# A change to a kernel

A Trainium2 kernel in raw Bass. Each change is traced through the code before it is run; then its result is given, and at the end why.

## The inputs

From the reference program:

~~~python
kernel_name = 'mk_gnn_resnorm_d4_gnn_r8_9f510f'
~~~

The reference program's inputs, by name, type and shape:

~~~text
x: float32 [6250, 128]
src: int32 [106250]
dst: int32 [106250]
edge_type_16: int32 [106250]
edge_type_8: int32 [106250]
L0_gnn_W1: float32 [16, 128, 128]
L0_gnn_root1: float32 [128, 128]
L0_gnn_b1: float32 [128]
L0_gnn_W2: float32 [16, 128, 128]
L0_gnn_root2: float32 [128, 128]
L0_gnn_b2: float32 [128]
L1_gnn_lin_w: float32 [128, 128]
L1_gnn_att_src: float32 [1, 8, 16]
L1_gnn_att_dst: float32 [1, 8, 16]
L1_gnn_gat_bias: float32 [128]
L1_gnn_proj_w: float32 [128, 128]
L1_gnn_proj_b: float32 [128]
L1_gnn_ln_gamma: float32 [128]
L1_gnn_ln_beta: float32 [128]
L2_gnn_basis_w: float32 [8, 128, 128]
L2_gnn_w_comp: float32 [8, 8]
L2_gnn_loop_w: float32 [128, 128]
L2_gnn_bias: float32 [128]
L2_gnn_res_w: float32 [128, 128]
L2_gnn_res_b: float32 [128]
L2_gnn_bn_gamma: float32 [128]
L2_gnn_bn_beta: float32 [128]
L3_gnn_W1_l: float32 [128, 128]
L3_gnn_W1_r: float32 [128, 128]
L3_gnn_b1: float32 [128]
L3_gnn_W2_l: float32 [128, 128]
L3_gnn_W2_r: float32 [128, 128]
L3_gnn_b2: float32 [128]
~~~

## The kernel

This version passes the check below. Parts that the changes do not touch are left out, as marked.

~~~python
import concourse.bass as bass
from concourse import mybir
from contextlib import ExitStack
FP32 = mybir.dt.float32
BF16 = mybir.dt.bfloat16
INT32 = mybir.dt.int32
ALU = mybir.AluOpType
ACT = mybir.ActivationFunctionType
AXIS = mybir.AxisListType
P = 128
NODES = 6250
EDGES = 106250
R16, R8 = 16, 8
HEADS = 8
HD = P // HEADS
# ... lines 16 to 22 left out
G = 8
# ... lines 24 to 46 left out
def mid(ap, n):
    return ap.unsqueeze(1).to_broadcast([ap.shape[0], n, ap.shape[1]])
def last(ap, n):
    return ap.unsqueeze(2).to_broadcast([ap.shape[0], ap.shape[1], n])
def build(nc, a, out):
    ctx = ExitStack()
    with ctx:
# ... lines 54 to 145 left out
        TH = G * HEADS
        SLOTS = 2 * G
        MW_COLS = P + 2 * HEADS
# ... lines 149 to 152 left out
        MW = of_tout(2 * G * MW_COLS).rearrange("p (b j f) -> p b j f", b=2, j=G)
# ... lines 154 to 158 left out
        SPARE = sb("SPARE", [P, 8 * P + 112])
# ... lines 160 to 165 left out
        PEN = of_h(TH, 2 * (P + 1)).rearrange("p (b e) -> p b e", b=2)
        scans = of_h(TH, 4 * P)
        seg_max, local_max, from_before, all_max = (scans[:, n * P:(n + 1) * P] for n in range(4))
        Z = of_h(P, 2 * 4 * TH).rearrange("p (b n x) -> p b n x", b=2, n=4)
# ... lines 170 to 181 left out
        RE = sb("RE", [HEADS, 1])
        V = sb("V", [TH, G, 2])
        ENDM = sb("ENDM", [TH, 2])
        LOOSE = sb("LOOSE", [TH, 2, G])
        jmask = sb("jmask", [TH, G])
        hsel64 = sb("hsel64", [TH, HEADS])
        sel64 = sb("sel64", [HEADS, TH])
        sel128 = SPARE[0:HEADS, 3 * P:4 * P]
        sel16 = sb("sel16", [HEADS, 2 * HEADS])
        one = sb("one", [P, 1])
        unused = sb("unused", [1, 2])
        RS = sb("RS", [P, 2])
        ZD = SPARE[:, 4 * P:5 * P].rearrange("p (t x) -> p t x", t=2)
# ... lines 195 to 284 left out
        PS = ctx.enter_context(nc.psum_tensor("PS", [P, 8, 512], FP32))
# ... lines 286 to 305 left out
        class Round:
            def __init__(self, name, kind, idx=None, table=None):
# ... lines 308 to 316 left out
                self.agg_free = sem(name + "_agg_free")
# ... lines 318 to 340 left out
        TWO = 2 * G
# ... lines 342 to 373 left out
        r_gat = Round("r_gat", "gat", idx1, t_gat)
# ... lines 375 to 430 left out
        chain_d, soft_d, ahead_d = sem("chain_d"), sem("soft_d"), sem("ahead_d")
        chain_p, xs_p, look_p, scale_p, acc_p = sem("chain_p"), sem("xs_p"), sem("look_p"), sem("scale_p"), sem("acc_p")
# ... lines 433 to 435 left out
        SOFT_D = ("diff", "rd", "own", "m", "rs", "sums", "aux")
# ... lines 437 to 441 left out
        def at(steps, k, step="all"):
            return (k + BEFORE) * len(steps) + (steps.index(step) + 1)
# ... lines 444 to 460 left out
        def meta_of(engine, k, at, n, most=NODES - 1):
# ... lines 462 to 487 left out
        def _(sp):
# ... lines 489 to 526 left out
            def windows(k, b, first):
# ... lines 528 to 530 left out
                for j in range(G):
                    sp.dma_start(WINDOWS[b][:, j * NEAR * R16:(j + 1) * NEAR * R16],
                                 one_over.rearrange("n r -> (n r)")[bass.ds(bases[j] * R16, NEAR * R16)].unsqueeze(0)
                                 .to_broadcast([P, NEAR * R16])).then_inc(win_in[b], 16)
# ... lines 535 to 560 left out
            def inputs_of(k, b):
                flag, base = meta_of(sp, k, 0, 2)
                sp.wait_ge(ahead_d, at(AHEAD_D, k - 2, "oht"))
                sp.dma_start(LROW[:, b, :], local_row[bass.ds(k * (G * P), G * P)].unsqueeze(0).to_broadcast([P, G * P]))\
# ... lines 565 to 575 left out
                sp.dma_start(SEG[:, b, :], seg_row.rearrange("t a -> (t a)")[bass.ds(k * SLOTS, SLOTS + 1)].unsqueeze(0)
                             .to_broadcast([HEADS, SLOTS + 1])).then_inc(pen_in[b], 16)
# ... lines 578 to 580 left out
            sp.wait_ge(r_gat.agg_free, TWO + TILES)
# ... lines 582 to 591 left out
            sp.dma_start(dense_place[:, :], span_row[0:1, :].to_broadcast([P, DENSE])).then_inc(span_in, 16)
# ... lines 593 to 627 left out
        def _(pool):
# ... lines 629 to 639 left out
            pool.iota(head_iota[:, :], [[HD, HEADS]], base=0, channel_multiplier=0, allow_small_or_imprecise_dtypes=True)
# ... lines 641 to 667 left out
            def gather_gat(r):
                pool.wait_ge(r.table.stored[0], 16 * r.table.stores)
                with pool.Fori(0, BATCHES // 4) as i:
                    for c in range(4):
                        k = 4 * i + c
                        pool.wait_ge(r.idx_staged, k + 1)
                        pool.wait_ge(soft_d, at(SOFT_D, k - 4, "m"))
# ... lines 675 to 696 left out
            gather_gat(r_gat)
            for t in STEPS:
                g = t
                if 0 <= g < GROUPS:
                    m, b = len(blocks_of(g)), g % 2
                    rows = XL[:, columns_of(g)].rearrange("p (n h c) -> p n h c", h=HEADS, c=HD)
                    pool.wait_ge(xl_in[xl_of(g)], 16)
                    pool.wait_ge(n1_d, AT_D["rec", g])
                    pool.tensor_tensor(rows, rows, OWN[b][:, 0:m, :].unsqueeze(3).to_broadcast([P, m, HEADS, HD]), ALU.mult)\
# ... lines 706 to 724 left out
        def _(act):
# ... lines 726 to 738 left out
            act.dma_start(wcomp[:, :], a["L2_gnn_w_comp"].rearrange("r b -> (r b)").unsqueeze(0)
                          .to_broadcast([P, R8 * R8])).then_inc(w_in, 16)
# ... lines 741 to 754 left out
            def mixed_round(m, rows, final):
                def stage(i, c):
                    act.copy(IDX[:, c, :], idx1[:, bass.ds(batch_of(i, c) * G, G)]).then_inc(mx_idx, 1)
                def step(i, c):
                    g = RING * i + c
                    if not isinstance(g, int) or g + 3 < SPARSE:
                        act.wait_ge(mx_sum, g * G + (m.g0 * G + TWO))
# ... lines 762 to 843 left out
                return stage, step
            def run_near(step, parts=((1, BATCHES // FOUR - 1),), ground=None):
                for c in range(FOUR):
                    step(0, c)
                for low, high in parts:
                    with act.Fori(low, high) as i:
                        for c in range(FOUR):
                            step(i, c)
                            if ground:
                                ground(i, c, low)
                for k in range(BATCHES - FOUR, BATCHES + 1):
                    step(k // FOUR, k % FOUR)
            for n, col in ((1, local), (3, key16), (5, start)):
                act.wait_ge(turn_ps, n + 1)
                act.copy(col[:, :], PS[:, 2 * (n % 4):2 * (n % 4) + 2, :].rearrange("p a n -> p (a n)")[:, 0:ROWB * P])\
                    .then_inc(turn_a, 1)
            stage, step = near_round(near_a)
            act.wait_ge(turn_sb, 1)
            for c in range(FOUR):
                stage(c, c)
            for n in range(N_XG):
                act.wait_ge(turn_ps, N_COLS + n + 1)
                w = min(512, XBLOCKS * P - 512 * n)
                act.copy(X[:, 512 * n:512 * n + w], PS[:, n % 8, 0:w]).then_inc(turn_a, 1)
            for c in range(CHUNKS):
                act.wait_ge(ground_ps, c + 1)
                act.activation(sums[:, c * CHUNK:(c + 1) * CHUNK], PS[:, c % 4, 0:CHUNK], ACT.Identity, bias=vec("L0_gnn_b1"))\
                    .then_inc(ground_sb, 1)
            for n in range(N_MATG):
                act.wait_ge(ground_ps, CHUNKS + n + 1)
                m = min(4, len(TURNED) - 4 * n)
                act.copy(turned[:, 4 * n:4 * n + m, :].rearrange("p q n -> p (q n)"), PS[:, n, 0:m * P]).then_inc(ground_sb, 1)
            act.wait_ge(ground_ps, CHUNKS + N_MATG + 1)
            act.copy(bias_rows[:, :, :].rearrange("o a f -> o (a f)"), PS[0:1, 3, 0:2 * P])
            act.copy(lin_cat[:, :], PS[:, 2, 0:P + 3 * HEADS]).then_inc(ground_sb, 1)
            act.wait_ge(over_out, 16)
            run_near(step)
            for g in range(GROUPS):
                act.wait_ge(h_ps, g + 1)
                act.activation(h_rows(g), PS[:, g % 4, 0:len(blocks_of(g)) * P], ACT.Relu).then_inc(h_made, 1)
            act.wait_ge(const_ps, 2)
            act.copy(CL[:, 0:P + 3 * HEADS], PS[:, 0, 0:P + 3 * HEADS])
            act.copy(CL[:, P + 3 * HEADS:], center_mat[:, :])
            act.copy(CPW, PS[:, 0, P + 3 * HEADS:2 * P + 3 * HEADS])
            act.copy(CGC, PS[:, 1, 0:P])
            act.copy(BC, PS[:, 1, P:2 * P])
            act.copy(PZ[:, 0:P], mat_t("L1_gnn_proj_w"))
            act.copy(ZC[:, 0:P], PS[:, 1, 2 * P:3 * P]).then_inc(const_sb, 1)
            act.wait_ge(const_ps, 3)
            act.copy(PZ[:, P:2 * P], PS[:, 2, 0:P])
            act.copy(ZC[:, P:2 * P], PS[:, 2, P:2 * P]).then_inc(const_sb, 1)
            stage, step = near_round(near_b)
            for c in range(FOUR):
                stage(c, c)
            act.wait_ge(h_stored, 16 * GROUPS)
            run_near(step)
            load_root(0)
            act.wait_ge(added, 2 * BATCHES)
            for g in range(GROUPS + 1):
                if g < GROUPS:
                    act.wait_ge(n0_ps, g + 1)
                    for n, q in enumerate(blocks_of(g)):
                        ins = act.activation(unread(q), n0_centered(g, n)[:, NL:], ACT.Square, accum_out=squares[:, q:q + 1])
                    ins.then_inc(n0_root, 1)
                    act.wait_ge(n0_root, 2 * g + 1)
                    here = slice(blocks_of(g)[0], blocks_of(g)[-1] + 1)
                    act.activation(root[:, here], squares[:, here], ACT.Sqrt, bias=eps[:, 0:1], scale=1.0 / P).then_inc(n0_root, 1)
                if g > 0:
                    act.wait_ge(n0_inv, g)
                    for n, q in enumerate(blocks_of(g - 1)):
                        ins = act.activation(lin_rows(g - 1)[:, n, :], n0_products(g - 1, n), ACT.Copy,
                                             scale=inv_root[:, q:q + 1])
                    ins.then_inc(n0_lin, 1)
            def acc_copy(k, b):
                act.wait_ge(acc_p, at(ONE, k))
# ... lines 919 to 924 stand in the diff
                act.activation(RE[:, :], RD[:, :], ACT.Exp).then_inc(soft_a, 1)
            def one_hot_gat(k, b):
                act.wait_ge(acc_p, at(ONE, k - 2))
                act.wait_ge(r_gat.agg_ready, (k - 1) * G + TWO)
                for j in range(G):
                    ins = act.activation(hot(b)[:, j, :], iota_f[:, :], ACT.Abs, bias=local[:, bass.ds(k * G + j, 1)], scale=-1.0)
                ins.then_inc(hot_gap, 1)
                act.wait_ge(hot_gap, k + 1)
                act.activation(OH[:, b, :], OH[:, b, :], ACT.Relu, bias=one[:, :], scale=-1.0).then_inc(hot_a, 1)
            def look_copy(k, b):
                act.wait_ge(look_p, at(ONE, k))
                look = PS[:, 6, 0:3 * NL * G].rearrange("p (j s h) -> p j s h", j=G, s=3)
                act.copy(Z[:, b, Z_LOOP:Z_ANY, :].rearrange("p n (j h) -> p j n h", h=HEADS),
                         look[:, :, 0, :].rearrange("p j (n h) -> p j n h", n=2)).then_inc(look_a, 1)
            def stage_gat(k, c):
                act.copy(IDX[:, c, :], r_gat.idx[:, bass.ds(k * G, G)]).then_inc(r_gat.idx_staged, 1)
            def slot(i, c):
                k, b = 4 * i + c, c % 2
                now = k if isinstance(i, int) else 4
                if 1 <= now <= BATCHES:
                    soften(k - 1, 1 - b)
                if now < BATCHES - 3:
                    stage_gat(k + 3, (c + 3) % 4)
                if now < BATCHES - 1:
                    look_copy(k + 1, 1 - b)
                if now < BATCHES:
                    one_hot_gat(k, b)
                if 1 <= now <= BATCHES:
                    acc_copy(k - 1, 1 - b)
            act.activation(RE[:, :], one[0:HEADS, :], ACT.Exp)
            act.wait_ge(gat_zeroed, 2)
            act.wait_ge(t_gat.stored[0], 16 * t_gat.stores)
            for c in range(3):
                stage_gat(c, c)
            look_copy(0, 0)
            for c in range(4):
                slot(0, c)
            with act.Fori(1, BATCHES // 4 - 1) as i:
                for c in range(4):
                    slot(i, c)
            for k in range(BATCHES - 4, BATCHES + 2):
                slot(k // 4, k % 4)
            load_root(1)
            for t in STEPS:
                g = t - 1
                if 0 <= g < GROUPS:
                    act.wait_ge(n1_p, AT_P["UT", g])
                    if g >= 2:
                        act.wait_ge(n1_p, AT_P["Z", g - 2])
                    w = len(blocks_of(g)) * P
                    act.activation(UT[g % 2][:, 0:w], PS[:, 4, 0:w], ACT.Identity, bias=vec("L1_gnn_gat_bias")).then_inc(n1_a, 1)
                g = t - 2
                if 0 <= g < GROUPS:
                    act.wait_ge(n1_d, AT_D["Z", g])
                    for n, q in enumerate(blocks_of(g)):
                        ins = act.activation(unread(q), ZB[g % 2][:, n, 0:P], ACT.Square, accum_out=squares[:, q:q + 1])
                    ins.then_inc(n1_a, 1)
                    act.wait_ge(n1_a, AT_A["sq", g])
                    here = slice(blocks_of(g)[0], blocks_of(g)[-1] + 1)
                    act.activation(root[:, here], squares[:, here], ACT.Sqrt, bias=eps[:, 0:1], scale=1.0 / P).then_inc(n1_a, 1)
                g = t - 3
                if 0 <= g < GROUPS:
                    act.wait_ge(n1_d, AT_D["y", g])
                    for n, q in enumerate(blocks_of(g)):
                        ins = act.activation(unread(q), X[:, q * P:(q + 1) * P], ACT.Square, accum_out=squares[:, q:q + 1])
                    ins.then_inc(n1_a, 1)
                    act.wait_ge(n1_a, AT_A["sq2", g])
                    here = slice(blocks_of(g)[0], blocks_of(g)[-1] + 1)
                    act.activation(root[:, here], squares[:, here], ACT.Sqrt, bias=eps[:, 0:1], scale=1.0 / P).then_inc(n1_a, 1)
            for g in range(GROUPS):
                act.wait_ge(begin_ps, g + 1)
                act.copy(XF[:, columns_of(g)], PS[:, g % 4, 0:len(blocks_of(g)) * P]).then_inc(begin_sb, 1)
            for g in range(GROUPS):
                act.wait_ge(begin_ps, GROUPS + g + 1)
                act.activation(sums[:, columns_of(g)], PS[:, 4 + g % 4, 0:len(blocks_of(g)) * P], ACT.Identity,
# ... lines 1000 to 1023 left out
        def _(pe):
            for n in (count.agg_ready, r_gat.agg_ready, mx_sum):
                pe.sem_inc(n, TWO)
# ... lines 1027 to 1029 left out
            for s in (xs_p, look_p, scale_p, acc_p):
# ... lines 1031 to 1066 left out
            def sum_tiles(r, k, b, ready, look=None, bank=None, flag=None):
# ... lines 1068 to 1072 left out
                with pe.If(flag > 0):
# ... lines 1074 to 1077 left out
                    pe.wait_ge(r.agg_free, k * G + G)
# ... lines 1079 to 1081 left out
                with pe.Else():
# ... lines 1083 to 1086 left out
                    for j in range(G):
                        pe.wait_ge(r.agg_free, k * G + (TWO + j))
# ... lines 1089 to 1100 left out
            def edges_done(r):
                return (r.agg_free, TWO + TILES)
# ... lines 1103 to 1214 left out
                            pe.wait_ge(added, K - 1)
                        nc.tensor.matmul(PS[:, 5, 0:P], MADE[1 - b][:, :], PLACED[1 - b][:, :], start=True, stop=True).then_inc(placed, 1)
                    for n in range(5, len(tiles)):
                        count_tile(i, c, n, tiles[n])
                for c in range(FOUR):
                    step(0, c)
                for low, high in parts:
                    with pe.Fori(low, high) as i:
                        for c in range(FOUR):
                            step(i, c)
                            if ground:
                                ground(i, c, low)
                for k in range(BATCHES - FOUR, BATCHES + 1):
                    step(k // FOUR, k % FOUR)
            near_round(near_a)
            pe.wait_ge(added, BATCHES)
            for g in range(GROUPS):
                if g >= 4:
                    pe.wait_ge(h_made, g - 3)
                for n, q in enumerate(blocks_of(g)):
                    ins = nc.tensor.transpose(PS[:, g % 4, n * P:(n + 1) * P], sums[:, q * P:(q + 1) * P], ident[:, :])
                ins.then_inc(h_ps, 1)
            for g in range(GROUPS):
                pe.wait_ge(h_relu, g + 1)
                if g >= 4:
                    pe.wait_ge(root_sb, g - 3)
                here = columns_of(g)
                nc.tensor.matmul(PS[:, 4 + g % 4, 0:here.stop - here.start], mat("L0_gnn_root2"), H[:, here],
                                 start=True, stop=True).then_inc(root_ps, 1)
            pe.wait_ge(root_sb, GROUPS)
            pe.wait_ge(h_made, GROUPS)
            pe.wait_ge(gc_made, 1)
            nc.tensor.matmul(PS[:, 0, 0:P + 3 * HEADS], center_mat[:, :], lin_cat[:, :], start=True, stop=True)
            nc.tensor.matmul(PS[:, 0, P + 3 * HEADS:2 * P + 3 * HEADS], center_mat[:, :], mat("L1_gnn_proj_w"),
                             start=True, stop=True).then_inc(const_ps, 1)
            nc.tensor.matmul(PS[:, 1, 0:P], center_mat[:, :], GC, start=True, stop=True)
            nc.tensor.matmul(PS[:, 1, P:2 * P], vec("L1_gnn_ln_beta").to_broadcast([P, P]), center_mat[:, :], start=True, stop=True)
            nc.tensor.matmul(PS[:, 1, 2 * P:3 * P], vec("L1_gnn_proj_b").to_broadcast([P, P]), center_mat[:, :],
                             start=True, stop=True).then_inc(const_ps, 1)
            pe.wait_ge(const_sb, 1)
            nc.tensor.matmul(PS[:, 2, 0:P], CPW, GC, start=True, stop=True)
            nc.tensor.matmul(PS[:, 2, P:2 * P], vec("L1_gnn_proj_b").to_broadcast([P, P]), CGC,
                             start=True, stop=True).then_inc(const_ps, 1)
            pe.wait_ge(const_sb, 2)
            pe.wait_ge(w2_in, 16)
            near_round(near_b)
            pe.wait_ge(added, 2 * BATCHES)
            for g in range(GROUPS):
                if g >= 2:
                    pe.wait_ge(n0_lin, g - 1)
                    pe.wait_ge(n0_x, g - 1)
                for n, q in enumerate(blocks_of(g)):
                    nc.tensor.matmul(n0_centered(g, n), sums[:, q * P:(q + 1) * P], CL[:, GATW:], start=True, stop=True)
                    ins = nc.tensor.matmul(n0_products(g, n), sums[:, q * P:(q + 1) * P], CL[:, 0:GATW], start=True, stop=True)
                ins.then_inc(n0_ps, 1)
            pe.wait_ge(n0_lin, GROUPS)
            pe.wait_ge(n0_x, GROUPS)
            def absorb(s, n):
                pe.wait_ge(s, n)
                pe.sem_inc(g_passed, 1)
            def transpose_logits(k, b):
                absorb(ahead_d, at(AHEAD_D, k, "any"))
                nc.tensor.transpose(PS[0:TH, 3, 0:P], Z[:, b, Z_ANY, :], ident[:, :]).then_inc(xs_p, 1)
            def look_up(k, c, at_i, flag):
                b = c % 2
                absorb(ahead_d, at(AHEAD_D, k, "oht"))
                absorb(g_in[b], at_i * (16 * G))
                def products(windows):
                    for j, window in enumerate(windows):
                        ins = nc.tensor.matmul(PS[:, 6, j * 3 * NL:(j + 1) * 3 * NL], OHT[:, j, :],
                                               AW[:, b, window, :, :].rearrange("p s h -> p (s h)"), start=True, stop=True)
                    ins.then_inc(look_p, 1)
                with pe.If(flag > 0):
                    products([0] * G)
                with pe.Else():
# ... lines 1290 to 1295 stand in the diff
                    nc.tensor.transpose(PS[0:2 * HEADS, 2, P:2 * P], ACC_OUT[:, P:MW_COLS], ident[:, :]).then_inc(r_gat.agg_ready, G)
                with pe.Else():
                    for j in range(G):
                        pe.wait_ge(r_gat.agg_free, k * G + (TWO + j))
                        nc.tensor.matmul(PS[:, 2, 0:P], MW[:, b, j, 0:P], hot(b)[:, j, :], start=True, stop=True)
                        nc.tensor.matmul(PS[0:2 * HEADS, 2, P:2 * P], MW[:, b, j, P:MW_COLS], hot(b)[:, j, :],
                                         start=True, stop=True).then_inc(r_gat.agg_ready, 1)
            def slot(i, c):
                k, b = 4 * i + c, c % 2
                now = k if isinstance(i, int) else 4
                if 2 <= now <= BATCHES + 1:
                    flag_total, = meta_of(pe, k - 2, 0, 1)
                if now < BATCHES - 1:
                    flag_next, = meta_of(pe, k + 1, 0, 1)
                if now < BATCHES:
                    absorb(chain_d, at(CHAIN_D, k, "ends"))
                    nc.tensor.matmul(PS[0:HEADS, 4, 0:SLOTS], hsel64[:, :], V[:, :, :].rearrange("p j a -> p (j a)"),
                                     start=True, stop=True).then_inc(chain_p, 1)
                if now < BATCHES - 1:
                    look_up(k + 1, (c + 1) % 4, 2 * i + ((c + 1) // 2 + 1), flag_next)
                if 2 <= now <= BATCHES + 1:
                    total(k - 2, b, flag_total)
                if now < BATCHES:
                    absorb(chain_d, at(CHAIN_D, k, "row_b"))
# ... lines 1320 to 1327 stand in the diff
                    for j in range(G):
                        ins = nc.tensor.matmul(PS[:, 1 - b, 0:MW_COLS], hot(1 - b)[:, j, :], MW[:, 1 - b, j, :],
                                               start=j == 0, stop=j == G - 1)
                    ins.then_inc(acc_p, 1)
                if now < BATCHES:
                    absorb(chain_d, at(CHAIN_D, k, "back"))
                    nc.tensor.transpose(PS[:, 5, 0:TH], all_max, ident[0:TH, 0:TH]).then_inc(chain_p, 1)
                if now < BATCHES - 1:
                    transpose_logits(k + 1, 1 - b)
            flag_first, = meta_of(pe, 0, 0, 1)
            look_up(0, 0, 1, flag_first)
            transpose_logits(0, 0)
            for c in range(4):
                slot(0, c)
            with pe.Fori(1, BATCHES // 4 - 1) as i:
                for c in range(4):
                    slot(i, c)
            for k in range(BATCHES - 4, BATCHES + 2):
                slot(k // 4, k % 4)
            pe.wait_ge(*edges_done(r_gat))
            for t in STEPS:
                g = t - 1
                if 0 <= g < GROUPS:
                    pe.wait_ge(n1_g, AT_G["U", g])
                    if g >= 1:
                        pe.wait_ge(n1_a, AT_A["UT", g - 1])
                    for n in range(len(blocks_of(g))):
                        ins = nc.tensor.transpose(PS[:, 4, n * P:(n + 1) * P], UB[g % 2][:, n * P:(n + 1) * P], ident[:, :])
                    ins.then_inc(n1_p, 1)
                g = t + 1
                if 0 <= g < GROUPS:
                    if g >= 2:
                        pe.wait_ge(n1_d, AT_D["U", g - 2])
                    for n, q in enumerate(blocks_of(g)):
                        here = slice(q * P, (q + 1) * P)
                        nc.tensor.matmul(PS[:, 2 + g % 2, n * 2 * HEADS:(n + 1) * 2 * HEADS], aux[0:2 * HEADS, here], den_sel[:, :],
                                         start=True, stop=True)
                        ins = nc.tensor.transpose(PS[:, g % 2, n * P:(n + 1) * P], sums[:, here], ident[:, :])
                    ins.then_inc(n1_p, 1)
                g = t - 1
                if 0 <= g < GROUPS:
                    pe.wait_ge(n1_a, AT_A["UT", g])
                    if g >= 1:
                        pe.wait_ge(n1_d, AT_D["Z", g - 1])
                    for n in range(len(blocks_of(g))):
                        ins = nc.tensor.matmul(PS[:, 5 + n // 2, n % 2 * 2 * P:(n % 2 + 1) * 2 * P], UT[g % 2][:, n * P:(n + 1) * P], PZ,
                                               start=True, stop=True)
                    ins.then_inc(n1_p, 1)
            for g in range(GROUPS):
                pe.wait_ge(n1_d, AT_D["x2", g])
                if g >= 4:
                    pe.wait_ge(begin_sb, g - 3)
                for n, q in enumerate(blocks_of(g)):
                    ins = nc.tensor.transpose(PS[:, g % 4, n * P:(n + 1) * P], X[:, q * P:(q + 1) * P], ident[:, :])
                ins.then_inc(begin_ps, 1)
            for g in range(GROUPS):
                pe.wait_ge(begin_sb, g + 1 if g < 4 else GROUPS + g - 3)
                here = columns_of(g)
                nc.tensor.matmul(PS[:, 4 + g % 4, 0:here.stop - here.start], mat("L2_gnn_loop_w"), XF[:, here],
                                 start=True, stop=True).then_inc(begin_ps, 1)
            pe.wait_ge(begin_sb, 2 * GROUPS)
            pe.wait_ge(pads, 1)
            pe.wait_ge(mixed, R8 * R8 + R8)
            def residual(i, c, low):
                if c == 0 and low == 1:
                    pe.wait_ge(res_act, i)
                    nc.tensor.matmul(PS[:, 7, 0:CHUNK], mat("L2_gnn_res_w"), XF[:, bass.ds((i - 1) * CHUNK, CHUNK)],
                                     start=True, stop=True).then_inc(res_pe, 1)
            def mixed_round(m):
                def products(bank, e, low, high):
                    for h in range(low, high):
                        ins = nc.tensor.matmul(PS[:, bank, 0:3 * P], NEIGH[e][:, h, 0:P], XS[:, h, :],
                                               start=h == 0, stop=h == XBLOCKS - 1)
                    return ins
# ... lines 1402 to 1448 left out
                def collect(i, c, flag):
                    g, b = RING * i + c, c % 2
                    with pe.If(flag > 0):
                        pe.wait_ge(mx_in[c], i * (16 * G) + (m.landed[c] + 16 * G))
                        pe.wait_ge(mx_oh, g + (m.g0 + 1))
                        pe.wait_ge(mx_add, g * G + (m.g0 * G + TWO))
# ... lines 1455 to 1457 left out
                    with pe.Else():
                        pe.wait_ge(mx_in[c], i * (16 * G) + (m.landed[c] + 16 * G))
                        pe.wait_ge(mx_oh, g + (m.g0 + 1))
                        for j in range(G):
                            pe.wait_ge(mx_add, g * G + (m.g0 * G + TWO + j))
# ... lines 1463 to 1499 left out
                pe.wait_ge(mx_add, (m.g0 + SPARSE) * G + TWO)
# ... lines 1501 to 1520 left out
        def _(dve):
            for n in (count.agg_free, r_gat.agg_free, mx_add):
                dve.sem_inc(n, TWO)
# ... lines 1524 to 1526 left out
            dve.sem_inc(soft_d, BEFORE * len(SOFT_D))
# ... lines 1528 to 1537 left out
            square = ident[0:TH, 0:TH].rearrange("p (j h) -> p j h", h=HEADS)
# ... lines 1539 to 1542 left out
            link(dve.tensor_copy(sel128[:, :].rearrange("o (h c) -> o h c", c=HD), last(eye, HD)))
            link(dve.tensor_copy(sel16[:, :].rearrange("o (t h) -> o t h", t=2), mid(eye, 2)))
            link(dve.tensor_scalar(below[:, 0:HEADS], head_iota[:, :], pidx[:, 0:1], 0.0, ALU.subtract, ALU.is_le))
            link(dve.tensor_scalar(hsel[:, :], head_iota[:, :], pidx[:, 0:1], -float(HD), ALU.subtract, ALU.is_gt))
# ... lines 1547 to 1621 left out
            def add_tiles(r, k, b, ready=(), meta_k=None):
                flag, base = meta_k or meta_of(dve, k, 0, 2)
                with dve.If(flag > 0):
                    for s, v in ready:
                        dve.wait_ge(s, v)
                    dve.wait_ge(r.agg_ready, k * G + (TWO + G))
                    dve.wait_ge(r.agg_free, k * G + TWO)
                    add_window(r, base, b).then_inc(r.agg_free, G)
                with dve.Else():
# ... lines 1631 to 1633 left out
                    for j in range(G):
                        dve.wait_ge(r.agg_ready, k * G + (TWO + j + 1))
                        dve.wait_ge(r.agg_free, k * G + (TWO + j))
                        add_window(r, bases[j], b).then_inc(r.agg_free, 1)
# ... lines 1638 to 1671 left out
            def correct(d, c, n, offset):
# ... lines 1673 to 1680 left out
                dve.tensor_tensor(column, column, SIDE[:, n, :].unsqueeze(2), ALU.add).then_inc(mx_cor, 1)
# ... lines 1682 to 1834 left out
            near_round(near_b, mix)
            dve.wait_ge(const_sb, 2)
            dve.memset(LOGITS[:, XBLOCKS * NL:], 0.0)
            for g in range(GROUPS):
                blocks = blocks_of(g)
                here, m = slice(blocks[0], blocks[-1] + 1), len(blocks)
                dve.wait_ge(n0_root, 2 * g + 2)
                dve.reciprocal(inv_root[:, here], root[:, here]).then_inc(n0_inv, 1)
                dve.wait_ge(n0_inv, g + 1)
                n = min(2, m)
                dve.tensor_tensor(LOGITS[:, blocks[0] * NL:(blocks[-1] + 1) * NL].rearrange("p (a n h) -> p a n h", n=n, h=NL),
                                  n0_logits(g, m), inv_root[:, here].rearrange("p (a n) -> p a n", n=n).unsqueeze(3)
                                  .to_broadcast([P, m // n, n, NL]), ALU.mult)
                for n, q in enumerate(blocks):
                    ins = dve.scalar_tensor_tensor(X[:, q * P:(q + 1) * P], n0_centered(g, n)[:, NL:], inv_root[:, q:q + 1], BC,
                                                   ALU.mult, ALU.add)
                ins.then_inc(n0_x, 1)
            dve.wait_ge(n0_x, GROUPS)
            logits = LOGITS.rearrange("p (k h) -> p k h", h=NL)
            loops = logits[:, :, 0:HEADS]
            dve.tensor_tensor(loops, loops, logits[:, :, HEADS:NL], ALU.add).then_inc(split, 1)
            dve.wait_ge(split, 1)
            dve.scalar_tensor_tensor(loops, loops, SLOPE, loops, ALU.mult, ALU.max).then_inc(split, 1)
            dve.wait_ge(split, 2)
            dve.tensor_copy(SPLIT[:, :, 0, :], logits).then_inc(split, 1)
            for n in range(2):
                dve.wait_ge(split, 2 * n + 3)
                dve.tensor_tensor(logits, logits, SPLIT[:, :, n, :], ALU.subtract).then_inc(split, 1)
                dve.wait_ge(split, 2 * n + 4)
                dve.tensor_copy(SPLIT[:, :, n + 1, :], logits).then_inc(split, 1)
            dve.wait_ge(t_gat.stored[0], 16 * t_gat.stores)
            dve.memset(PEN, 0.0).then_inc(pen_zero, 1)
            dve.wait_ge(pen_zero, 1)
            dve.wait_ge(gat_zeroed, 2)
            def ahead(k, b, at_i):
                dve.wait_ge(lrow_in[b], 16 * at_i)
                dve.wait_ge(look_p, at(ONE, k - 1))
                dve.tensor_scalar(OHT[:, :, :].rearrange("p j e -> p (j e)"), LROW[:, b, :], pidx[:, 0:1], None,
                                  ALU.is_equal).then_inc(ahead_d, 1)
            def look_part(k, b, n):
                look = PS[:, 6, 0:3 * NL * G].rearrange("p (j s h) -> p j s h", j=G, s=3)
                to = Z[:, b, Z_LOOP:Z_ANY, :].rearrange("p n (j h) -> p j n h", h=HEADS)
                if n == 1:
                    dve.wait_ge(look_a, at(ONE, k))
                else:
                    dve.wait_ge(ahead_d, at(AHEAD_D, k, "look1"))
                dve.tensor_tensor(to, to, look[:, :, n, :].rearrange("p j (n h) -> p j n h", n=2), ALU.add).then_inc(ahead_d, 1)
            def ahead_own(k, step):
                dve.wait_ge(ahead_d, at(AHEAD_D, k, step))
            def chain_own(k, step):
                dve.wait_ge(chain_d, at(CHAIN_D, k, step))
            def soft_own(k, step):
                dve.wait_ge(soft_d, at(SOFT_D, k, step))
            def edge_sum(k, c, at_i):
                z = Z[:, c % 2, :, :]
                dve.wait_ge(r_gat.gathered[c], at_i * (16 * G))
                ahead_own(k, "look2")
                dve.tensor_tensor(z[:, Z_EDGE, :].rearrange("p (j h) -> p j h", h=HEADS), gat_rows(c)[:, :, P:GATW],
                                  z[:, Z_TARGET, :].rearrange("p (j h) -> p j h", h=HEADS), ALU.add).then_inc(ahead_d, 1)
            def edge_lrelu(k, b):
                edge = Z[:, b, Z_EDGE, :]
                ahead_own(k, "sum")
                dve.scalar_tensor_tensor(edge, edge, SLOPE, edge, ALU.mult, ALU.max).then_inc(ahead_d, 1)
            def edge_or_loop(k, b):
                z = Z[:, b, :, :]
                ahead_own(k, "edge")
                dve.wait_ge(xs_p, at(ONE, k - 1))
                dve.tensor_tensor(z[:, Z_ANY, :], z[:, Z_EDGE, :], z[:, Z_LOOP, :], ALU.max).then_inc(ahead_d, 1)
            def differences(k, b):
                dve.wait_ge(chain_p, at(CHAIN_P, k, "maxima"))
                dve.tensor_tensor(ZD[:, :, :], Z[:, b, Z_EDGE:Z_LOOP + 1, :], mid(PS[:, 5, 0:TH], 2), ALU.subtract).then_inc(soft_d, 1)
                chain_own(k, "carry")
                dve.tensor_tensor(RD[:, :], RZ[:, 0:1], RZ[:, 1:2], ALU.subtract).then_inc(soft_d, 1)
            def messages(k, c):
# ... lines 1909 to 1918 stand in the diff
                dve.tensor_tensor_scan(local_max, PEN[:, b, 0:P], PS[0:TH, 3, 0:P], -BIG, ALU.add, ALU.max).then_inc(chain_d, 1)
                chain_own(k, "local")
                dve.tensor_tensor_scan(seg_max[:, ::-1], PEN[:, b, 1:P + 1][:, ::-1], local_max[:, ::-1], -BIG,
                                       ALU.add, ALU.max).then_inc(chain_d, 1)
            def tile_ends(k):
                chain_own(k, "segment")
                dve.tensor_tensor(V[:, :, :], last(jmask[:, :], 2), mid(scans[:, 0:2 * P:2 * P - 1], G), ALU.mult).then_inc(chain_d, 1)
            def across_tiles(k, b, before):
                dve.wait_ge(chain_p, at(CHAIN_P, k, "row"))
                dve.tensor_tensor_scan(ROW_F[:, :], SEG[:, b, 0:SLOTS], PS[0:HEADS, 4, 0:SLOTS], CARRY[:, :],
                                       ALU.add, ALU.max).then_inc(chain_d, 1)
                chain_own(k, "row_f")
                dve.tensor_tensor_scan(ROW_B[:, ::-1], SEG[:, b, 1:SLOTS + 1][:, ::-1], ROW_F[:, ::-1], -BIG,
                                       ALU.add, ALU.max).then_inc(chain_d, 1)
                if before:
                    soft_own(k - 1, "rd")
                chain_own(k, "row_b")
                dve.tensor_tensor(RZ[:, 0:1], CARRY[:, :], ROW_B[:, 0:1], ALU.min).then_inc(chain_d, 1)
                dve.tensor_copy(RZ[:, 1:2], ROW_B[:, 0:1]).then_inc(chain_d, 1)
                chain_own(k, "old")
                dve.tensor_copy(CARRY[:, :], ROW_B[:, SLOTS - 1:SLOTS]).then_inc(chain_d, 1)
            def final_ends(k):
                dve.wait_ge(chain_p, at(CHAIN_P, k, "ends"))
                final = PS[0:TH, 4, 0:SLOTS].rearrange("p (j a) -> p a j", a=2)
                for a in range(2):
                    dve.scalar_tensor_tensor(LOOSE[:, a, :], final[:, a, :], 1.0, jmask[:, :], ALU.mult, ALU.mult,
                                             accum_out=ENDM[:, a:a + 1]).then_inc(chain_d, 1)
            def forward(k, b):
                chain_own(k, "end_first")
                dve.tensor_tensor_scan(from_before, PEN[:, b, 0:P], seg_max, ENDM[:, 0:1], ALU.add, ALU.max).then_inc(chain_d, 1)
            def back(k, b):
                chain_own(k, "forward")
                dve.tensor_tensor_scan(all_max[:, ::-1], PEN[:, b, 1:P + 1][:, ::-1], from_before[:, ::-1], ENDM[:, 1:2],
# ... lines 1952 to 1958 stand in the diff
                soft_own(k, "rs")
                dve.tensor_scalar(sums[:, bass.ds(base, 1)], sums[:, bass.ds(base, 1)], RS[:, 0:1], None, ALU.mult)                    .then_inc(soft_d, 1)
            def rescale_aux(k, base):
                dve.tensor_scalar(aux[0:2 * HEADS, bass.ds(base, 1)], aux[0:2 * HEADS, bass.ds(base, 1)],
                                  RS[0:2 * HEADS, 1:2], None, ALU.mult).then_inc(soft_d, 1)
            def slot(i, c):
                k, b = 4 * i + c, c % 2
                now = k if isinstance(i, int) else 4
                half = 2 * i + c // 2
                if now < BATCHES:
                    tile_maxima(k, b, half + 1)
                if 1 <= now <= BATCHES:
                    differences(k - 1, 1 - b)
                if now < BATCHES:
                    tile_ends(k)
                if now < BATCHES - 1:
                    ahead(k + 1, 1 - b, half + 1 + b)
                if 1 <= now <= BATCHES:
                    messages(k - 1, (c + 3) % 4)
                if now >= 1:
                    base, flag_total, base_total = meta_of(dve, k - 1, 1, 3)
                if now < BATCHES:
                    across_tiles(k, b, now >= 1)
                if 2 <= now <= BATCHES + 1:
                    add_tiles(r_gat, k - 2, 2, [(soft_d, at(SOFT_D, k - 2, "aux"))], (flag_total, base_total))
                if now < BATCHES:
                    final_ends(k)
                    forward(k, b)
                if now < BATCHES - 1:
                    look_part(k + 1, 1 - b, 1)
                if now < BATCHES:
                    back(k, b)
                if now < BATCHES - 1:
                    look_part(k + 1, 1 - b, 2)
                if 1 <= now <= BATCHES:
                    rescale_of(k - 1)
                if now < BATCHES - 1:
                    edge_sum(k + 1, (c + 1) % 4, i + (c + 1) // 4 + 1)
                if 1 <= now <= BATCHES:
                    rescale_sums(k - 1, base, now >= 2)
                if now < BATCHES - 1:
                    edge_lrelu(k + 1, 1 - b)
                if 1 <= now <= BATCHES:
                    rescale_aux(k - 1, base)
                if now < BATCHES - 1:
                    edge_or_loop(k + 1, 1 - b)
            def next_edges(k, c, at_i):
                edge_sum(k, c, at_i)
                edge_lrelu(k, c % 2)
                edge_or_loop(k, c % 2)
            ahead(0, 0, 1)
            for n in (1, 2):
                look_part(0, 0, n)
            next_edges(0, 0, 1)
            for c in range(4):
                slot(0, c)
            with dve.Fori(1, BATCHES // 4 - 1) as i:
                for c in range(4):
                    slot(i, c)
            for k in range(BATCHES - 4, BATCHES + 2):
                slot(k // 4, k % 4)
            dve.wait_ge(r_gat.agg_free, TWO + TILES)
            for t in STEPS:
                g = t
                if 0 <= g < GROUPS:
                    m, b = len(blocks_of(g)), g % 2
                    dens = PS[:, 2 + b, 0:m * 2 * HEADS].rearrange("p (n h) -> p n h", h=2 * HEADS)
                    dve.wait_ge(n1_p, AT_P["T", g])
                    if g >= 2:
                        dve.wait_ge(n1_g, AT_G["V", g - 2])
                    dve.tensor_scalar(DEN[b][:, 0:m, :], dens[:, :, 0:HEADS], 1e-30, None, ALU.max).then_inc(n1_d, 1)
                    dve.wait_ge(n1_d, AT_D["rec", g] - 2)
                    dve.reciprocal(REC[b][:, 0:m, :], DEN[b][:, 0:m, :]).then_inc(n1_d, 1)
                    dve.wait_ge(n1_d, AT_D["rec", g] - 1)
                    dve.tensor_tensor(OWN[b][:, 0:m, :], dens[:, :, HEADS:], REC[b][:, 0:m, :], ALU.mult).then_inc(n1_d, 1)
                    if g >= 2:
                        dve.wait_ge(n1_p, AT_P["UT", g - 2])
                    dve.tensor_tensor(UB[b][:, 0:m * P].rearrange("p (n h c) -> p n h c", h=HEADS, c=HD),
                                      PS[:, b, 0:m * P].rearrange("p (n h c) -> p n h c", h=HEADS, c=HD),
                                      REC[b][:, 0:m, :].unsqueeze(3).to_broadcast([P, m, HEADS, HD]), ALU.mult).then_inc(n1_d, 1)
# ... lines 2039 to 2108 left out
            dve.tensor_tensor(gaps_of, firsts[:, :, 0:2, :],
                              firsts[:, :, 0:1, 0:1].to_broadcast([1, DENSE, 2, G]), ALU.subtract).then_inc(keyed, 1)
# ... lines 2111 to 2116 left out
            def mixed_round(m, rows):
                def hot_sparse(i, c):
                    g, b, n = RING * i + c, c % 2, batch_of(i, c) * G
                    if not isinstance(g, int) or m.g0 + g >= 2:
                        dve.wait_ge(mx_sum, g * G + (m.g0 * G + TWO - G))
# ... lines 2122 to 2151 left out
                def wide(d, e, at_i):
                    dve.wait_ge(mx_ld[e], at_i * 16 + 16 * (m.d0 // 2 + 1))
                    dve.sem_inc(near_passed, 1)
                    dve.wait_ge(mx_add, d * (2 * G) + (m.g0 * G + TWO))
# ... lines 2156 to 2202 left out
                def add_dense(d, base, before):
                    dve.wait_ge(mx_placed, d + (m.d0 + 1))
                    dve.wait_ge(mx_add, before * G + (m.g0 * G + TWO + G))
                    dst = sums[:, bass.ds(base, P)]
                    dve.tensor_tensor(dst, dst, PS[:, 7, 0:P], ALU.add).then_inc(mx_dense, 1)
                def add_sparse(g, dense, flag, base, k):
                    with dve.If(flag > 0):
                        if not isinstance(dense, int) or dense + m.d0 > 0:
                            dve.wait_ge(mx_dense, dense + m.d0)
                        dve.wait_ge(mx_sum, g * G + (m.g0 * G + TWO + G))
                        dve.wait_ge(mx_add, g * G + (m.g0 * G + TWO))
                        dst = sums[:, bass.ds(base, P)]
                        dve.tensor_tensor(dst, dst, PS[:, 6, 0:P], ALU.add).then_inc(mx_add, G)
                    with dve.Else():
# ... lines 2217 to 2219 left out
                        for j in range(G):
                            dve.wait_ge(mx_sum, g * G + (m.g0 * G + TWO + j + 1))
                            dve.wait_ge(mx_add, g * G + (m.g0 * G + TWO + j))
# ... lines 2223 to 2360 left out
~~~

## The check

Each version is built for the chip and then run in the instruction-level simulator with its race detector on. The run must end, and the outputs must be finite and agree with the reference within bounds. A version can fail by a data race, a semaphore race, a deadlock, NaN or inf, wrong values, a read of memory that it has not written, or a refusal by the build. The simulator fills memory that was never written with NaN and refuses most reads of bytes that still belong to an earlier tile.

## Change 1, to the kernel above

~~~diff
--- before.py
+++ after.py
@@ -919,6 +919,7 @@
                 act.copy(ACC_OUT, PS[:, b, 0:MW_COLS]).then_inc(acc_a, 1)
             def soften(k, b):
                 act.wait_ge(soft_d, at(SOFT_D, k, "diff"))
+                act.activation(PS[:, 7, 0:TH], ZD[:, 0, :], ACT.Exp)
                 act.activation(MW[:, b, :, P:MW_COLS].rearrange("p j (t h) -> p t j h", t=2),
                                ZD[:, :, :].rearrange("p t (j h) -> p t j h", h=HEADS), ACT.Exp).then_inc(soft_a, 1)
                 act.wait_ge(soft_d, at(SOFT_D, k, "rd"))
@@ -1290,6 +1291,7 @@
                     products(range(G))
             def total(k, b, flag):
                 absorb(acc_a, at(ONE, k))
+                absorb(soft_d, at(SOFT_D, k, "rs"))
                 with pe.If(flag > 0):
                     pe.wait_ge(r_gat.agg_free, k * G + TWO)
                     nc.tensor.transpose(PS[:, 2, 0:P], ACC_OUT[:, 0:P], ident[:, :])
@@ -1320,8 +1322,9 @@
                     nc.tensor.matmul(PS[0:TH, 4, 0:SLOTS], sel64[:, :], ROW_B[:, :], start=True, stop=True).then_inc(chain_p, 1)
                 if 1 <= now <= BATCHES:
                     absorb(soft_a, at(SOFT_A, k - 1, "exp8"))
-                    nc.tensor.matmul(PS[:, 7, 0:1], sel128[:, :], RE[:, :], start=True, stop=True)
-                    nc.tensor.matmul(PS[0:2 * HEADS, 7, 2:3], sel16[:, :], RE[:, :], start=True, stop=True).then_inc(scale_p, 1)
+                    absorb(r_gat.agg_free, (k - 1) * G + TWO)
+                    nc.tensor.matmul(PS[:, 2, 2 * P:2 * P + 1], sel128[:, :], RE[:, :], start=True, stop=True)
+                    nc.tensor.matmul(PS[0:2 * HEADS, 2, 2 * P + 2:2 * P + 3], sel16[:, :], RE[:, :], start=True, stop=True).then_inc(scale_p, 1)
                     absorb(soft_d, at(SOFT_D, k - 1, "m"))
                     absorb(hot_a, at(ONE, k - 1))
                     absorb(acc_a, at(ONE, k - 3))
@@ -1909,10 +1912,11 @@
                 b = c % 2
                 dve.wait_ge(soft_a, at(SOFT_A, k, "exp"))
                 own = MW[:, b, :, P + HEADS:MW_COLS]
+                shares = PS[:, 7, 0:TH].rearrange("p (j h) -> p j h", h=HEADS)
                 dve.tensor_tensor(own, own, last(start[:, bass.ds(k * G, G)], HEADS), ALU.mult).then_inc(soft_d, 1)
                 dve.tensor_tensor(MW[:, b, :, 0:P].rearrange("p j (h c) -> p j h c", c=HD),
                                   gat_rows(c)[:, :, 0:P].rearrange("p j (h c) -> p j h c", c=HD),
-                                  MW[:, b, :, P:P + HEADS].unsqueeze(3).to_broadcast([P, G, HEADS, HD]), ALU.mult)                    .then_inc(soft_d, 1)
+                                  shares.unsqueeze(3).to_broadcast([P, G, HEADS, HD]), ALU.mult)                    .then_inc(soft_d, 1)
             def tile_maxima(k, b, at_i):
                 dve.wait_ge(xs_p, at(ONE, k))
                 dve.wait_ge(pen_in[b], 32 * at_i)
@@ -1952,7 +1956,7 @@
                                        ALU.add, ALU.max).then_inc(chain_d, 1)
             def rescale_of(k):
                 dve.wait_ge(scale_p, at(ONE, k))
-                dve.tensor_copy(RS[:, :], PS[:, 7, 0:4:2]).then_inc(soft_d, 1)
+                dve.tensor_copy(RS[:, :], PS[:, 2, 2 * P:2 * P + 4:2]).then_inc(soft_d, 1)
             def rescale_sums(k, base, before):
                 if before:
                     dve.wait_ge(r_gat.agg_free, k * G + TWO)
~~~

### Trace

1. The hunks, in order.
 - ACT `soften` gains `act.activation(PS[:, 7, 0:TH], ZD[:, 0, :], ACT.Exp)`, with no increment.
 - PE `total` gains `absorb(soft_d, at(SOFT_D, k, "rs"))`.
 - PE `slot` moves two scale products from bank 7 columns 0 and 2 to bank 2 columns 256 and 258, behind `absorb(r_gat.agg_free, (k - 1) * G + TWO)`.
 - DVE `messages` reads `shares` from bank 7 instead of `MW`.
 - DVE `rescale_of` reads bank 2 with `2 * P:2 * P + 4:2`.

2. Shapes and legality. TH = 8·8 = 64; `ZD[:, 0, :]` is [128, 64] ordered (j h), and `shares` splits it as (j h). The old source, `MW[..., P:P+HEADS]`, held the same t = 0 exponentials. `PS` is FP32, so ACT's PSUM write has 4-byte elements. The product takes one PSUM tensor input, within the Trainium skill's PSUM limit of one for VectorE. Slice 256:260:2 selects 256 and 258, exactly the written columns.

3. Are the shares written before they are read? ACT issues the new activation, then the exponential carrying `.then_inc(soft_a, 1)`. DVE waits `soft_a` at "exp". The Trainium skill's PSUM page calls the ScalarE queue strict FIFO, and engine-attached increments fire on completion, so the count covers both. The same count protects `ZD` from the next `differences`.

4. Can ACT overwrite bank 7 while DVE still reads it? `soften(k)` waits for "diff" of k, (k + BEFORE)·7 + 1. "m" of k-1 is (k - 1 + BEFORE)·7 + 4, three increments earlier on the same DVE queue. For k = 1 with the BEFORE part removed: 8 against 4. The single copy of bank 7 is enough.

5. Who else touches bank 7? PE's scale products have left it. The printed GAT loop uses banks 0/1, 2, 3, 4, 5, 6. Before the loop, PE waits `n0_lin` and `n0_x`; "diff" of 0 follows DVE's earlier work. After it, Z products use `5 + n // 2`, banks 5 and 6 for four blocks. Bank 7 returns only in the later begin and residual work.

6. Does scale(k-1) collide with DVE's `add_tiles(k-2)` on bank 2? `agg_free` starts at TWO = 16 and gains 8 per batch. At slot 1 the wait is 16, met at once. At slot 2 it is 24, after batch 0. At slot 50 it is 408, batches 0 to 48. At slot BATCHES it covers batch BATCHES-2. So the sums are out of bank 2 before the scale products enter, in either `If` branch.

7. Does total(k-1) in slot k+1 overwrite the scales before `rescale_of(k-1)` reads them? The new absorb waits "rs" of k-1, the increment of exactly that copy. In between PE writes nothing else to bank 2. Its start flags clear bits only, and no group accumulates there: each product has `start=True, stop=True`.

8. Does the new wait form a cycle? Slot k: PE emits "ends" products, look-up, total(k-2), then the row product in bank 4, then waits on `agg_free`. DVE: `across_tiles(k)` needs "row", already issued; `add_tiles(k-2)` needs total(k-2), already issued, and its own "aux" of k-2; `final_ends(k)` follows with its product issued before the wait. total(k-2) needs "rs" of k-2, from DVE slot k-1, fed by scale(k-2) in PE slot k-1. ACT's `one_hot_gat(k)` needs `agg_ready` through k-2, also earlier. Every edge points backwards.

9. Column 258 on partitions 16 to 127 is not written by the [16, 1] product. Is it NaN? `PS[:, n % 8, 0:w]` at n = 2 and `PS[:, g % 4, ...]` transposes filled bank 2 to column 511 across the partitions. Those values are finite, and `rescale_aux` uses only `RS[0:2 * HEADS, 1:2]`.

10. The added absorbs raise `g_passed` more often; no printed line waits on it, and the left-out lines cannot be checked. `soft_d` and `agg_free` are each raised by DVE alone in printed lines, so their counts stay unambiguous. After the loop, `edges_done` orders bank 2's reuse, since the last "rs" precedes the last add on DVE.

11. Weighing: the riskiest new access is scale(k-1) sharing bank 2 with the totals. It is closed before by `absorb(r_gat.agg_free, (k - 1) * G + TWO)` and after by the "rs" absorb. No fault was met, so the forecast is a pass.

Verdict before the run: it passes the check (chance of passing: 90 in 100).

### Result

The version passed the check. It also gave the right result on a Trainium2 chip.

## Why change 1 passed

A near version failed with a data race:

~~~text
PsumBankConflict: PSUM bank conflict (core 0): PE WRITE(PS) and the earlier DVE READ(PS) both use PSUM bank 2, partitions 0-31, and nothing orders them: the earlier instruction is DVE instruction #5535 and engine PE is only synchronized with DVE instructions through #5534.
Prior Instruction I-27104 : DVE TensorCopy wait:S[scale_p]>=107 out=[dt.float32@RS_set:[[2, 128], [1, 2]]] in=[dt.float32@PS_set+1280:[[4096, 128], [2, 2]]]  update:S[soft_d]++1
[cut]
~~~

From that version to this one:

~~~diff
--- before.py
+++ after.py
@@ -1292,4 +1292,5 @@
             def total(k, b, flag):
                 absorb(acc_a, at(ONE, k))
+                absorb(soft_d, at(SOFT_D, k, "rs"))
                 with pe.If(flag > 0):
                     pe.wait_ge(r_gat.agg_free, k * G + TWO)
~~~

The tightest place is PSUM bank 2, which holds both the scale products that `rescale_of` reads and the totals. In `total`, `absorb(soft_d, at(SOFT_D, k, "rs"))` makes PE wait until that copy has finished. The near version lacks only this line. Its message names the DVE TensorCopy of `PS_set+1280`: 1280 = 2·512 + 256, bank 2 column 256. The PE writer is not named; likely it is a transpose or product in `total`.

The other waits stop short. `agg_free` in `total(k)` covers adds through k-1, and `add_tiles(k-1)` stands before `rescale_of(k)` on DVE. In most slots `transpose_logits`, waiting for "any", also covers the copy, but it stops at `now < BATCHES - 1`. In the last slots the final covering wait is likely chain_d "back", whose scan directly precedes the copy. That fits "only synchronized with DVE instructions through #5534", with the copy at #5535.

The opposite order, adds before the next scales, rests on `absorb(r_gat.agg_free, (k - 1) * G + TWO)`.

The Trainium skill's PSUM page states the rule: different engines must be kept apart by bank and quadrant, disjoint columns included. The message applies it. A chip run of the near version: not run.

The trace in hindsight. Step 7 decided it: it named the "rs" absorb as what keeps the totals off unread scales. It did not see that this matters chiefly in the tail, where `transpose_logits` has stopped.

False details: step 4, "three increments earlier": 8 - 4 is four ("rs", "sums", "aux", "diff"). Step 5, "Bank 7 returns only in the later begin and residual work": `add_dense` also reads `PS[:, 7, 0:P]`. Step 8, "then the row product in bank 4": by the DVE waits, the first bank 4 product serves "row" and the later one "ends". None changes the verdict.

Step 10 left waits on `g_passed` in left-out lines open; the pass settles that for this version. Step 9 leaned on earlier writers of bank 2 partly left out.

To carry over. To carry over: when a result moves into a PSUM bank that another engine's stage reuses, check in both directions that the writer is ordered after the read, for example by a wait for an increment on the read or on a later compute instruction of the reading engine, and check the last trips, where waits from the steady loop drop out.
